# A change to a kernel

A Trainium2 kernel in raw Bass. Each change is traced through the code before it is run; then its result is given, and at the end why.

## The inputs

The reference program's inputs, by name, type and shape:

~~~text
x: float32 [50000, 128]
src: int32 [25000]
dst: int32 [25000]
edge_attr_4: float32 [25000, 4]
edge_attr_8: float32 [25000, 8]
edge_type_8: int32 [25000]
node_vec1: float32 [50000, 1]
node_vec1_n2: float32 [50000, 1]
L0_gnn_W: float32 [128, 128]
L1_gnn_W: float32 [2, 8, 128, 128]
L1_gnn_att_q: float32 [2, 128, 1]
L1_gnn_att_k: float32 [2, 128, 1]
L1_gnn_bias: float32 [2, 128]
L2_gnn_w1_s: float32 [32, 32]
L2_gnn_w1_v: float32 [32, 32]
L2_gnn_Wfc1: float32 [8, 64]
L2_gnn_Wfc2: float32 [64, 128]
L2_gnn_w2_s: float32 [2, 32, 32]
L2_gnn_w2_v: float32 [2, 32, 32]
L3_gnn_ln_g: float32 [128]
L3_gnn_ln_b: float32 [128]
L3_gnn_W1: float32 [128, 128]
L3_gnn_a1s: float32 [4, 32]
L3_gnn_a1d: float32 [4, 32]
L3_gnn_b1: float32 [128]
L3_gnn_W2: float32 [128, 128]
L3_gnn_a2s: float32 [8, 16]
L3_gnn_a2d: float32 [8, 16]
L3_gnn_b2: float32 [128]
L3_gnn_Wu: float32 [256, 128]
L3_gnn_bu: float32 [128]
~~~

## The kernel

This version passes the check below. Parts that the changes do not touch are left out, as marked.

~~~python
from collections import namedtuple
from contextlib import ExitStack
import numpy as np
import concourse.bass as bass
from concourse import mybir
F32 = mybir.dt.float32
F16 = mybir.dt.float16
I32 = mybir.dt.int32
ALU = mybir.AluOpType
ACT = mybir.ActivationFunctionType
AX = mybir.AxisListType
N, D = 50000, 128
E = 25000
P = 128
J = 4
HW = J * P
EP = -(-E // 1024) * 1024
T = EP // P
W = EP // P
EROWS = E // W
HL = 512
NPAD = -(-N // HL) * HL
HR = NPAD // HL
HFULL, HLEFT = N // HL, N % HL
R_ = 8
NREL_LAYERS = 2
MUL, NSC, HID = 32, 8, 64
H1, O1, H2, O2 = 4, 32, 8, 16
NH = H1 + H2
EPS_LN = 1e-5
EPS_SM = 1e-16
BIG = 1e30
# ... lines 33 to 37 left out
class Chain:
    def __init__(self, eng, sem, per=0, g=None):
        self.eng, self.sem, self.per, self.n, self.i, self.g = eng, sem, per, 0, None, g
        self.base = 0
    def turn(self, i):
        if self.i is None:
            self.base = self.n
        else:
            assert self.n == self.per, (self.n, self.per)
        self.n, self.i = 0, i
    def step(self, instruction):
        instruction.then_inc(self.sem, 1)
        self.n += 1
        value = self.n if self.i is None else self.i * self.per + self.n + self.base
        self.eng.wait_ge(self.sem, value)
        if self.g:
            self.eng.sem_inc(self.g.state.waits, 1)
def wait_alone(g, eng, sem, value):
    eng.wait_ge(sem, value)
    eng.sem_inc(g.state.waits, 1)
# ... lines 58 to 61 left out
        self.sems, self.runs, self.waits, self.msg = [], 0, None, None
def edges_copy(nc, g):
    ctx = ExitStack()
    s_pad, s_in, s_copy, s_v, s_flag, s_pe = (g.sem("ec_" + n) for n in ("pad", "in", "copy", "v", "flag", "pe"))
    with ctx:
        sb = lambda n, s, d=F32: ctx.enter_context(nc.sbuf_tensor(n, s, d))
        one = sb("ec_one", [P, 3, W], I32)
        zero = sb("ec_zero", [P, W * NSC])
# ... lines 70 to 115 left out
    ctx = ExitStack()
# ... lines 117 to 119 left out
    s_row, s_taken, s_tri, s_col, s_v, s_place, s_read, s_put = (
        g.sem("ep_" + n) for n in ("row", "taken", "tri", "col", "v", "place", "read", "put"))
    with ctx:
        sb = lambda n, s, d=F32: ctx.enter_context(nc.sbuf_tensor(n, s, d))
        row = sb("ep_row", [P, E])
        part = sb("ep_part", [P, EC], I32)
# ... lines 126 to 135 left out
        def tiles(eng, body):
            with eng.Fori(0, FULL) as i:
                body(i, i * P, P)
            body(FULL, FULL * P, LEFT)
# ... lines 140 to 147 left out
                def body(i, base, n):
                    wait_alone(g, sp, s_read, i + 1)
                    for k, a in enumerate((g.src, g.dst, g.typ)):
                        sp.dma_start(lists[0:n, k:k + 1], a[bass.ds(base, n)].unsqueeze(1)).then_inc(s_col, 16)
                    sp.dma_start(a4[0:n, :], g.attr4[bass.ds(base, n), :]).then_inc(s_col, 16)
                    sp.dma_start(a8[0:n, :], g.attr8[bass.ds(base, n), :]).then_inc(s_col, 16)
# ... lines 154 to 163 left out
                def body(i, base, n):
                    wait_alone(g, pool, s_place, i + 1)
                    wait_alone(g, pool, s_col, i * 80 + 80)
                    for dest, rows in outs:
                        k = 1 if dest is g.dst_s else 0
                        pool.indirect_dma_start(dest, bass.IndirectOffsetOnAxis(ap=place[0:n, k:k + 1], axis=0), rows[0:n, :], None).then_inc(s_put, 16)
                    wait_alone(g, pool, s_put, i * 80 + 80)
                    pool.sem_inc(s_read, 1)
# ... lines 172 to 196 left out
    ctx = ExitStack()
# ... lines 198 to 232 left out
    ctx = ExitStack()
    s_load, s_vec, s_back, s_v, s_wide, s_pe = (g.sem("ei_" + n) for n in ("load", "vec", "back", "v", "wide", "pe"))
# ... lines 235 to 239 left out
        sb = lambda n, s, d=F32: ctx.enter_context(nc.sbuf_tensor(n, s, d))
# ... lines 241 to 246 left out
        back = sb("ei_back_t", [TH, 2, K, P])
# ... lines 248 to 295 left out
    ctx = ExitStack()
    s_v = g.sem("cl_v")
    with ctx:
        has, part, alls = (ctx.enter_context(nc.sbuf_tensor("cl_" + n, [P, T], F32)) for n in ("has", "part", "alls"))
# ... lines 300 to 315 left out
def prelude(nc, g):
    ctx = ExitStack()
    s_ld, s_z, s_zd, s_big, s_bl, s_pe, s_v, s_d, s_w = (g.sem("wt_" + n) for n in ("ld", "z", "zd", "big", "bl", "pe", "v", "d", "w"))
# ... lines 319 to 321 left out
    with ctx:
        sb = lambda n, s, d=F32: ctx.enter_context(nc.sbuf_tensor(n, s, d))
        zero = sb("wt_zero", [P, 3 * P])
# ... lines 325 to 332 left out
        part = sb("nn_partf", [P, 2, 2, T])
# ... lines 334 to 338 left out
        hist, upto, line = (sb("nn_" + n, [HR, HL]) for n in ("hist", "upto", "line"))
        total, first = sb("nn_total", [P, 1]), sb("nn_first", [HR, 1])
# ... lines 341 to 360 left out
        S, V = MUL, 3 * MUL
# ... lines 362 to 479 left out
def stats(v, c, g, x4, st, mv, done):
    for j in range(J):
        last = v.bn_stats(st[:, j, :], x4[:, j, :])
    c.step(last)
    v.sem_inc(g.state.waits, 1)
    for j in range(J):
        last = v.bn_aggr(mv[:, j, :], st[:, j, :])
    last.then_inc(done, 1)
def rstd(a, g, c, mv, rs, done):
    c.step(a.activation(rs[:, :], mv[:, :, 1], ACT.Ln, bias=g.eps_ln[:, :]))
    a.activation(rs[:, :], rs[:, :], ACT.Exp, scale=-0.5).then_inc(done, 1)
def normalise(v, x4, mv, rs, y4, done):
    for j in range(J):
        last = v.tensor_scalar(y4[:, j, :], x4[:, j, :], mv[:, j, 0:1], rs[:, j:j + 1], ALU.subtract, ALU.mult)
    last.then_inc(done, 1)
def transpose4(pe, g, ps, y4, done):
    for j in range(J):
        last = pe.transpose(ps[:, j * P:(j + 1) * P], y4[:, j, :], g.ident[:, :])
    last.then_inc(done, 1)
def four(t):
    return t.rearrange("p (j f) -> p j f", j=J)
class Cut:
    def __init__(self, H):
        self.H, self.size = H, H * HW
        self.full, self.left = EP // self.size, EP % self.size // HW
    def turns(self, h):
        return self.full + (h < self.left)
    def sweep(self, eng, body):
        with eng.Fori(0, self.full) as i:
            body(i, range(self.H))
        if self.left:
            body(self.full, range(self.left))
    def sweep_ahead(self, eng, load, store):
        every, rest = range(self.H), range(self.left)
        load(0, every)
        with eng.Fori(0, self.full - 1) as i:
            load(i + 1, every)
            store(i, every)
        if self.left:
            load(self.full, rest)
        store(self.full - 1, every)
        if self.left:
            store(self.full, rest)
    def now(self, i, h):
        return self.H * i + h + 1 + self.H
    def before(self, i, h):
        return self.H * i + h + 1
    def credit(self, eng, *sems):
        for s in sems:
            eng.sem_inc(s, self.H)
    def span(self, i, h):
        return bass.ds(i * self.size + h * HW, HW)
    def tiles(self, i, h):
        return bass.ds(i * self.H * J + h * J, J)
    def edge_rows(self, a, base, i, h):
        return a[bass.ds(i * self.size + base + h * HW, HW), :].rearrange("(j p) f -> p j f", p=P)
    def row_part(self, a, i, h):
        return a[self.span(i, h)].partition_broadcast(P)
    def allocators(self, nc, ctx, prefix):
        sb = lambda n, s, d=F32: ctx.enter_context(nc.sbuf_tensor(prefix + n, s, d))
        each_part = lambda n, s, d=F32: [sb(f"{n}{h}", s, d) for h in range(self.H)]
        bank = lambda n: [ctx.enter_context(nc.psum_tensor(f"{prefix}{n}{h}", [P, HW], F32)) for h in range(self.H)]
        return sb, each_part, bank
class Block:
    def __init__(self, i, k, unroll):
        self.i, self.k, self.unroll = i, k, unroll
    def slot(self, buffers):
        return self.k % buffers
    def uses(self, buffers):
        return self.i * (self.unroll // buffers) + self.k // buffers
    def now(self):
        return self.i * self.unroll + self.k + 1 + Line.CREDIT
    def back(self, blocks):
        return self.i * self.unroll + self.k + 1 + Line.CREDIT - blocks
    def span(self):
        return bass.ds(self.i * (self.unroll * HW) + self.k * HW, HW)
    def tiles(self):
        return bass.ds(self.i * (self.unroll * J) + self.k * J, J)
    def edge_rows(self, a, first=0):
        return a[bass.ds(self.i * (self.unroll * HW) + (self.k * HW + first), HW), :].rearrange("(j p) f -> p j f", p=P)
    def row_part(self, a):
        return a[self.span()].partition_broadcast(P)
class Line:
    CREDIT = 4
    COUNT = EP // HW
    def __init__(self, unroll, head, lag):
        self.unroll, self.head, self.lag = unroll, head, lag
        self.loops, self.rest = divmod(self.COUNT - head, unroll)
    def credit(self, eng, *sems):
        for s in sems:
            eng.sem_inc(s, self.CREDIT)
    def sweep(self, eng, turn, *chains):
# ... lines 572 to 586 left out
def gather(pool, table, index, dest, done, first=0):
    for j in range(J):
        pool.indirect_dma_start(dest[:, j, :], None, table, bass.IndirectOffsetOnAxis(ap=index[:, j:j + 1], axis=0),
                                element_offset=first).then_inc(done, 16)
class Pair(Block):
    SIZE = 2 * HW
    COUNT = -(-N // SIZE)
    def now(self, m=1):
        return self.i * (2 * self.unroll) + (2 * self.k + m + 1 + 2 * Line.CREDIT)
    def back(self, pairs, m=1):
        return self.i * (2 * self.unroll) + (2 * self.k + m + 1 + 2 * Line.CREDIT - 2 * pairs)
# ... lines 598 to 606 left out
class Braid:
    def __init__(self, unroll, head, loops, lag, blocks):
        self.unroll, self.head, self.loops = unroll, head, loops
        self.turns = max(Pair.COUNT, Line.COUNT if blocks else 0) + lag
        assert head + loops * unroll < Pair.COUNT
    def credit(self, eng, *sems):
        for s in sems:
            eng.sem_inc(s, Line.CREDIT)
# ... lines 615 to 617 left out
    def sweep(self, eng, turn, *chains):
        def fixed(t):
            some = lambda kind, count: lambda lag: kind(0, t - lag, self.unroll) if 0 <= t - lag < count else None
# ... lines 621 to 635 left out
        last = v.bn_stats(st[:, j, :], x8(j))
# ... lines 637 to 639 left out
        last = v.bn_aggr(mv[:, j, :], st[:, j, :])
    last.then_inc(done, 1)
def node_rows(nc, g):
    SLOTS = 6
    braid = Braid(SLOTS, 8, 6, 6, False)
    ctx = ExitStack()
    names = "st bw ya t1 e1 yy zr ss q r2 x1".split()
    ev = events(g, "na_", names)
    s_v, s_p, s_c = g.sem("na_v"), g.sem("na_p"), g.sem("na_c")
    l_x, w_x = ([g.sem(f"na_{n}{k}") for k in range(SLOTS)] for n in ("lx", "wx"))
    w_1 = [g.sem(f"na_w1{k}") for k in range(2)]
    with ctx:
        sb = lambda n, s, d=F32: ctx.enter_context(nc.sbuf_tensor("na_" + n, s, d))
        some = lambda n, count, s: [sb(f"{n}{k}", s) for k in range(count)]
# ... lines 654 to 656 left out
        st = sb("st", [P, 2 * J, 6])
        mv = some("mv", 2, [P, 2 * J, 2])
        bw, ss, q = (some(n, 2, [P, 2 * J]) for n in ("bw", "ss", "q"))
        rs, n2 = (sb(n, [P, 2 * J]) for n in ("rs", "nsq"))
# ... lines 661 to 790 left out
            def turn(pair, _):
                p = pair(2)
                if p:
                    for m in MEMBERS:
                        pe.wait_ge(ev.ya, p.now(m))
                        pe.wait_ge(ev.e1, p.back(1, m))
                        transpose4(pe, g, pT[m], y[:, of(m), :], ev.t1)
                    for m in MEMBERS:
                        pe.wait_ge(ev.e1, p.now(m))
                        pe.wait_ge(ev.zr, p.back(2, m))
                        for j in range(J):
                            last = pe.matmul(pZ[p.slot(2)][m][:, j * P:(j + 1) * P], aT[:, m * J + j, :], g.w0[:, :], start=True, stop=True)
                        last.then_inc(ev.yy, 1)
            braid.sweep(pe, turn)
def layer0_edges(nc, g):
    braid = Braid(4, 6, 10, 4, True)
    ctx = ExitStack()
    ed = events(g, "e0_", "cp ti sc yy ss ssw ri q r2 x1 sx rx yx tx hx pq pe".split())
    nd = events(g, "nb_", "z sz rz nm hh zz sh rh nn t2 e2 o eo u ou fo".split())
    s_v, s_a, s_p, s_0 = g.sem("e0_v"), g.sem("e0_a"), g.sem("e0_p"), g.sem("e0_zero")
    two_sems = lambda n: [g.sem(f"e0_{n}{k}") for k in range(2)]
    l_s, l_k, w_x, w_q, l_n, w_o = (two_sems(n) for n in ("ls", "lk", "wx", "wq", "ln", "wo"))
    l_d = [g.sem(f"e0_ld{k}") for k in range(4)]
    with ctx:
        sb = lambda n, s, d=F32: ctx.enter_context(nc.sbuf_tensor("e0_" + n, s, d))
        some = lambda n, count, s, d=F32: [sb(f"{n}{k}", s, d) for k in range(count)]
        zs, zd = some("zs", 2, [P, J, XZ - Z_AT]), some("zd", 4, [P, J, XZ])
        keep, agg, x1, pq = some("keep", 2, [P, HW]), some("agg", 2, [P, HW]), some("x1", 2, [P, J, P]), some("pq", 2, [R_, HW])
        at_s, at_d = some("at_s", 2, [P, J], I32), some("at_d", 2, [P, J], I32)
# ... lines 820 to 831 left out
        bank = lambda n: ctx.enter_context(nc.psum_tensor("e0_" + n, [P, HW], F32))
        pS, pX, pY = bank("pS"), bank("pX"), [bank("pY0"), bank("pY1")]
# ... lines 834 to 893 left out
        def _(v):
# ... lines 895 to 901 left out
            def turn(pair, edges):
                e1, e2, e3, n1, n2, n3 = edges(1), edges(2), edges(3), pair(1), pair(2), pair(3)
                if e2:
                    at = norm[e2.slot(4)]
# ... lines 906 to 910 left out
                if e1:
                    s = e1.slot(2)
                    v.wait_ge(ed.ti, e1.now())
                    v.wait_ge(l_k[s], 16 * e1.uses(2) + 16)
                    v.wait_ge(ed.yy, e1.back(2))
                    v.wait_ge(ed.sc, e1.back(1))
                    v.tensor_tensor_scan(agg[s][:, :], keep[s][:, :], pS[:, :], agg[1 - s][:, HW - 1:HW], ALU.mult, ALU.add).then_inc(ed.sc, 1)
# ... lines 918 to 925 left out
                if n1:
                    s = n1.slot(2)
                    v.wait_ge(l_n[s], 16 * n1.uses(2) + 16)
                    for m in MEMBERS:
                        v.wait_ge(nd.zz, n1.back(2, m))
                        v.tensor_tensor(z[s][:, of(m), :], xin[s][:, of(m), :], g.b1_rows[:, :].unsqueeze(1).broadcast_to([P, J, P]), ALU.add).then_inc(nd.z, 1)
                    v.wait_ge(nd.z, n1.now())
                    v.wait_ge(nd.nm, n1.one_back(1))
                    pair_stats(v, c, g, lambda j: z[s][:, j, :], stz, mvz, nd.sz)
                if n2:
                    v.wait_ge(nd.hh, n2.now())
                    v.wait_ge(nd.nn, n2.back(1))
# ... lines 938 to 942 left out
                if n2:
                    v.wait_ge(nd.rh, n2.one())
                    for m in MEMBERS:
                        v.wait_ge(nd.t2, n2.back(1, m))
                        normalise(v, hh[:, of(m), :], mvh[:, of(m), :], rh[:, of(m)], n_[:, of(m), :], nd.nn)
                if e2:
# ... lines 949 to 951 left out
                    if e2.k >= 2:
                        v.wait_ge(w_x[s], 16 * e2.uses(2))
                    v.scalar_tensor_tensor(x1[s][:, :, :], zd[e2.slot(4)][:, :, 0:P], 1.0, et[:, :, :], ALU.add, ALU.subtract).then_inc(ed.x1, 1)
                    v.wait_ge(ed.x1, e2.now())
                    stats(v, c, g, x1[s], sx, mx, ed.sx)
                if n1:
                    v.wait_ge(nd.rz, n1.one())
                    v.wait_ge(nd.hh, n1.back(1))
                    v.scalar_tensor_tensor(nm[:, :], mvz[:, :, 0], -1.0, rz[:, :], ALU.mult, ALU.mult).then_inc(nd.nm, 1)
                if n3:
                    s = n3.slot(2)
                    if n3.k >= 2:
                        v.wait_ge(w_o[s], 16 * n3.uses(2))
# ... lines 965 to 968 left out
            braid.sweep(v, turn, c)
        @block.scalar
        def _(a):
            a.preload_act_table_set("natural_log_exp_and_others")
            c = Chain(a, s_a, 6 * braid.unroll)
            braid.credit(a, ed.cp, ed.ss, ed.ri, ed.r2, ed.rx, ed.hx, ed.pe, nd.rz, nd.rh)
            braid.credit_pairs(a, nd.hh, nd.e2, nd.eo)
            def turn(pair, edges):
                e1, e2, e3, n1, n2, n3 = edges(1), edges(2), edges(3), pair(1), pair(2), pair(3)
                if e3:
                    a.wait_ge(ed.sx, e3.now())
                    a.wait_ge(ed.yx, e3.back(1))
                    rstd(a, g, c, mx, rx, ed.rx)
# ... lines 982 to 986 left out
                if n2:
                    s = n2.slot(2)
                    a.wait_ge(nd.nm, n2.one())
                    for m in MEMBERS:
                        a.wait_ge(nd.zz, n2.back(1, m))
                        a.wait_ge(nd.nn, n2.back(1, m))
                        for j in range(m * J, (m + 1) * J):
                            last = a.activation(hh[:, j, :], z[s][:, j, :], ACT.Relu, scale=rz[:, j:j + 1], bias=nm[:, j:j + 1])
                        last.then_inc(nd.hh, 1)
                if e3:
                    a.wait_ge(ed.tx, e3.now())
                    a.wait_ge(ed.pq, e3.back(1))
                    a.activation(hTx[:, :], pX[:, :], ACT.Relu).then_inc(ed.hx, 1)
                if n3:
                    for m in MEMBERS:
# ... lines 1002 to 1004 left out
                        for k in range(2):
                            a.activation(eo[:, m, k, :], pO[m][:, k, :], ACT.Exp, bias=g.b12[:, k:k + 1])
                            last = a.activation(ro[:, m, k, :], pO[m][:, k, :], ACT.Relu, bias=g.b12[:, k:k + 1])
                        last.then_inc(nd.eo, 1)
                if e3:
                    a.wait_ge(ed.pq, e3.now())
                    if e3.k >= 2:
                        a.wait_ge(w_q[e3.slot(2)], 16 * e3.uses(2))
                    a.activation(pq[e3.slot(2)][:, :], pX[0:R_, :], ACT.Copy).then_inc(ed.pe, 1)
                if n2:
                    a.wait_ge(nd.sh, n2.one())
                    a.wait_ge(nd.nn, n2.back(1))
                    rstd(a, g, c, mvh, rh, nd.rh)
# ... lines 1018 to 1025 left out
                if e1:
                    a.wait_ge(l_s[e1.slot(2)], 64 * e1.uses(2) + 64)
                    a.activation(g.by_src[:, e1.tiles(), :], zs[e1.slot(2)][:, :, INFO_AT - Z_AT:], ACT.Copy).then_inc(ed.cp, 1)
                    a.wait_ge(l_d[e1.slot(4)], 64 * e1.uses(4) + 64)
                    a.activation(g.by_dst[:, e1.tiles(), :], zd[e1.slot(4)][:, :, INFO_AT:], ACT.Copy)
# ... lines 1031 to 1036 left out
                if n1:
                    a.wait_ge(nd.sz, n1.one())
                    a.wait_ge(nd.hh, n1.back(1))
                    rstd(a, g, c, mvz, rz, nd.rz)
                if n2:
                    for m in MEMBERS:
                        a.wait_ge(nd.t2, n2.now(m))
                        a.wait_ge(nd.o, n2.back(1, m))
                        a.activation(nT[:, of(m), :], four(pO[m][:, 1, :]), ACT.Identity, scale=g.ln_g[:, :], bias=g.ln_b[:, :]).then_inc(nd.e2, 1)
            braid.sweep(a, turn, c)
        @block.tensor
        def _(pe):
            braid.credit(pe, ed.ti, ed.yy, ed.tx, ed.pq)
            braid.credit_pairs(pe, nd.t2, nd.o, nd.ou)
            pe.wait_ge(s_0, 2)
            def turn(pair, edges):
                e1, e3, n2, n3 = edges(1), edges(3), pair(2), pair(3)
                if e1:
                    s, d = e1.slot(2), e1.slot(4)
                    pe.wait_ge(l_s[s], 64 * e1.uses(2) + 64)
                    pe.wait_ge(ed.sc, e1.back(1))
                    transpose4(pe, g, pS, zs[s][:, :, 0:P], ed.ti)
                    pe.wait_ge(l_d[d], 64 * e1.uses(4) + 64)
# ... lines 1060 to 1066 left out
                if e3:
# ... lines 1068 to 1070 left out
                    pe.wait_ge(ed.hx, e3.now())
                    pe.matmul(pX[0:R_, :], g.wq[:, 0:R_], hTx[:, :], start=True, stop=True).then_inc(ed.pq, 1)
                if n3:
                    for m in MEMBERS:
                        pe.wait_ge(nd.eo, n3.now(m))
                        pe.matmul(pO[m][:, 0, :], ones[0:1, :], bias[0:1, :, :], start=True, stop=False)
                    for m in MEMBERS:
                        pe.wait_ge(nd.u, n3.now(m))
                        for j in range(J):
                            o, cols = pO[m][:, 0, j * P:(j + 1) * P], slice(j * P, (j + 1) * P)
                            pe.matmul(o, ro[:, m, 0, cols], g.wu[:, 0, :], start=False, stop=False)
                            last = pe.matmul(o, ro[:, m, 1, cols], g.wu[:, 1, :], start=False, stop=j == J - 1)
                        last.then_inc(nd.ou, 1)
                if n2:
                    for m in MEMBERS:
                        pe.wait_ge(nd.nn, n2.now(m))
                        pe.wait_ge(nd.eo, n2.back(1, m))
                        transpose4(pe, g, pO[m][:, 1, :], n_[:, of(m), :], nd.t2)
                    for m in MEMBERS:
                        pe.wait_ge(nd.e2, n2.now(m))
                        pe.wait_ge(nd.fo, n2.back(1, m))
                        for k in range(2):
                            last = pe.matmul(pO[m][:, k, :], g.w12[:, k * P:(k + 1) * P], nT[:, of(m), :], start=True, stop=True)
# ... lines 1094 to 1212 stand in the diff
        self.ends, self.whole, self.carry = sb("ends", [P, most]), sb("whole", [P, most]), sb("carry", [P, most])
        self.row_ends, self.row_whole, self.row_carry = (sb(n, [most, P]) for n in ("rowe", "roww", "rowc"))
        self.totals = sb("totals", [P, 3])
        self.ps = ctx.enter_context(nc.psum_tensor(prefix + "ps", [P, 4, P], F32))
        self.ends_done, self.turned, self.row_done, self.back = (g.sem(prefix + n) for n in ("e", "t", "r", "b"))
        self.calls = 0
        self.g = g
    def prepare(self, v, c):
        g = self.g
        v.tensor_reduce(self.totals[:, 0:1], g.keep_w[:, :], AX.X, ALU.min)
        v.tensor_reduce(self.totals[:, 1:2], g.keepneg_w[:, :], AX.X, ALU.add)
        c.step(v.tensor_reduce(self.totals[:, 2:3], g.more_w[:, :], AX.X, ALU.min))
    def scan(self, v, c, kind, K, out, data):
        g, n = self.g, self.calls
        self.calls += 1
        mask, total, op0, op1, zero = dict(sum=(g.keep_w, 0, ALU.mult, ALU.add, 0.0), max=(g.keepneg_w, 1, ALU.add, ALU.max, -BIG),
                                           back=(g.more_w, 2, ALU.mult, ALU.add, 0.0))[kind]
        way = (lambda a: a[:, ::-1]) if kind == "back" else (lambda a: a)
        for k in range(K):
            last = v.tensor_tensor_scan(way(out(k)), way(mask[:, :]), way(data(k)), zero, op0, op1)
        c.step(last)
        end = 0 if kind == "back" else W - 1
        for k in range(K):
# ... lines 1236 to 1238 left out
        v.memset(self.row_carry[0:K, :], zero)
# ... lines 1240 to 1245 left out
        v.tensor_tensor_scan(way(self.row_carry[0:K, to]), way(self.row_whole[0:K, frm]), way(self.row_ends[0:K, frm]),
                             zero, op0, op1).then_inc(self.row_done, 1)
        v.wait_ge(self.back, n + 1)
        c.step(v.tensor_copy(self.carry[:, 0:K], self.ps[:, 2, 0:K]))
        for k in range(K):
            last = v.tensor_tensor_scan(way(out(k)), way(mask[:, :]), way(data(k)), self.carry[:, k:k + 1], op0, op1)
        c.step(last)
    def turns(self, pe, Ks):
        g = self.g
        for n, K in enumerate(Ks):
            pe.wait_ge(self.ends_done, n + 1)
            pe.transpose(self.ps[0:K, 0, :], self.ends[:, 0:K], g.ident[:, :])
            pe.transpose(self.ps[0:K, 1, :], self.whole[:, 0:K], g.ident[:, :]).then_inc(self.turned, 1)
            pe.wait_ge(self.row_done, n + 1)
            pe.matmul(self.ps[:, 2, 0:K], self.row_carry[0:K, :], g.ident[0:K, 0:K], start=True, stop=True).then_inc(self.back, 1)
def wide(a):
    return a.rearrange("(p w) -> p w", w=W)
def each(mask, K):
    return mask[:, :].unsqueeze(1).broadcast_to([P, K, W])
def edge_softmax(nc, g, layer):
    ctx = ExitStack()
    pre = f"s{layer}_"
    s_in, s_v, s_l, s_p, s_out = (g.sem(pre + n) for n in ("in", "v", "l", "p", "out"))
    with ctx:
        sb = lambda n, s: ctx.enter_context(nc.sbuf_tensor(pre + n, s, F32))
        pq, pb = sb("pq", [P, R_, W]), sb("pb", [P, R_, W])
        kq, logit, one, most, tot, al = (sb(n, [P, W]) for n in ("kq", "logit", "one", "most", "tot", "al"))
        seg = Segments(nc, ctx, g, pre, R_)
        block = ctx.enter_context(nc.Block())
        @block.sync
        def _(sp):
            for r in range(R_):
                sp.dma_start(pq[:, r, :], wide(g.pq_s[r, :])).then_inc(s_in, 16)
            sp.dma_start(kq[:, :], wide(g.kq_s)).then_inc(s_in, 16)
            sp.wait_ge(s_out, 1)
            sp.dma_start(wide(g.alpha_s), al[:, :]).then_inc(s_p, 16)
            sp.wait_ge(s_p, 16)
        @block.vector
        def _(v):
            c = Chain(v, s_v)
            seg.prepare(v, c)
            v.wait_ge(s_in, 16 * (R_ + 1))
            c.step(v.tensor_tensor(pq[:, :, :], pq[:, :, :], each(g.last_w, R_), ALU.mult))
            seg.scan(v, c, "back", R_, lambda k: pb[:, k, :], lambda k: pq[:, k, :])
            for r in range(R_):
                last = v.scalar_tensor_tensor(pq[:, r, :], g.typ_w[:, :], float(r), pb[:, r, :], ALU.is_equal, ALU.mult)
            c.step(last)
            for r in range(R_):
                c.step(v.tensor_tensor(kq[:, :], kq[:, :], pq[:, r, :], ALU.add))
            c.step(v.scalar_tensor_tensor(logit[:, :], kq[:, :], 0.2, kq[:, :], ALU.mult, ALU.max))
# ... lines 1296 to 1312 left out
        def _(pe):
            seg.turns(pe, (R_, 1, 1, 1, 1))
def aggregate(nc, g, layer):
    by = Cut(4)
    H = by.H
    ctx = ExitStack()
    pre = f"g{layer}_"
    ev = events(g, pre, "wt sc hT tr ro pq pe".split())
    s_0 = g.sem(pre + "zero")
    l_a, l_k, l_x, w_r, w_q = ([g.sem(f"{pre}{n}{h}") for h in range(H)] for n in ("la", "lk", "lx", "wr", "wq"))
    with ctx:
        sb, each_part, bank = by.allocators(nc, ctx, pre)
        al, keep, wt, agg, hT = (each_part(n, [P, HW]) for n in ("al", "keep", "wt", "agg", "hT"))
        rows = each_part("rows", [P, J, P])
        if layer:
            x1 = each_part("x1", [P, J, P])
        else:
            pq = each_part("pq", [R_, HW])
        pT, pQ = bank("pT"), bank("pQ")
        table, first = (g.h_tab, 0) if layer == 0 else (g.tab, N)
        block = ctx.enter_context(nc.Block())
        @block.sync
        def _(sp):
            def load(i, part):
                for h in part:
                    wait_alone(g, sp, ev.sc, by.before(i, h))
                    sp.dma_start(al[h][:, :], by.row_part(g.alpha_s, i, h)).then_inc(l_a[h], 16)
                    sp.dma_start(keep[h][:, :], by.row_part(g.keep_s, i, h)).then_inc(l_k[h], 16)
                    if layer:
                        wait_alone(g, sp, ev.ro, by.before(i, h))
                        sp.dma_start(x1[h][:, :, :], by.edge_rows(g.tab, N, i, h)).then_inc(l_x[h], 16)
            def store(i, part):
                for h in part:
                    wait_alone(g, sp, ev.ro, by.now(i, h))
                    sp.dma_start(by.edge_rows(table, first, i, h), rows[h][:, :, :]).then_inc(w_r[h], 16)
                    if not layer:
                        wait_alone(g, sp, ev.pe, by.now(i, h))
                        sp.dma_start(g.pq_s[:, by.span(i, h)], pq[h][:, :]).then_inc(w_q[h], 16)
            by.sweep_ahead(sp, load, store)
            for h in range(H):
                sp.wait_ge(w_r[h], 16 * by.turns(h))
                if not layer:
                    sp.wait_ge(w_q[h], 16 * by.turns(h))
        @block.vector
        def _(v):
            by.credit(v, ev.wt, ev.sc)
            v.memset(agg[H - 1][:, HW - 1:HW], 0.0).then_inc(s_0, 1)
            v.wait_ge(s_0, 1)
            if layer:
                by.credit(v, ev.ro)
            def body(i, part):
                for h in part:
                    v.wait_ge(l_a[h], 16 * i + 16)
                    v.tensor_tensor(wt[h][:, :], g.state.msg[:, by.span(i, h)], al[h][:, :], ALU.mult).then_inc(ev.wt, 1)
                for h in part:
                    v.wait_ge(ev.wt, by.now(i, h))
                    v.wait_ge(l_k[h], 16 * i + 16)
                    v.wait_ge(ev.hT, by.before(i, h))
                    v.wait_ge(ev.sc, by.now(i, h) - 1)
                    v.tensor_tensor_scan(agg[h][:, :], keep[h][:, :], wt[h][:, :], agg[h - 1][:, HW - 1:HW], ALU.mult, ALU.add).then_inc(ev.sc, 1)
# ... lines 1373 to 1380 left out
        def _(a):
# ... lines 1382 to 1384 left out
            def body(i, part):
                for h in part:
                    a.wait_ge(ev.sc, by.now(i, h))
                    a.wait_ge(ev.tr, by.before(i, h))
                    if not layer:
                        a.wait_ge(ev.pq, by.before(i, h))
                    a.activation(hT[h][:, :], agg[h][:, :], ACT.Relu, bias=g.b1_col[:, layer:layer + 1]).then_inc(ev.hT, 1)
# ... lines 1392 to 1401 left out
        def _(pe):
            by.credit(pe, ev.tr, ev.pq)
            def body(i, part):
                for h in part:
                    pe.wait_ge(ev.hT, by.now(i, h))
                    pe.wait_ge(ev.ro, by.before(i, h))
                    transpose4(pe, g, pT[h], four(hT[h][:, :]), ev.tr)
                    if layer == 0:
                        pe.wait_ge(ev.pe, by.before(i, h))
                        pe.matmul(pQ[h][0:R_, :], g.wq[:, R_:2 * R_], hT[h][:, :], start=True, stop=True).then_inc(ev.pq, 1)
            by.sweep(pe, body)
def interaction(nc, g):
    by = Cut(4)
    H = by.H
    ctx = ExitStack()
    names = "xx st rs ys ts hT ff at ac hd si hi ww wc y4 mm tm mc ll sc tb x3".split()
    ev = events(g, "i_", names)
    s_v, s_a, s_p, s_0 = (g.sem("i_" + n) for n in ("v", "a", "p", "zero"))
    l_s, l_8, l_4, l_k, l_x, w_x = ([g.sem(f"i_{n}{h}") for h in range(H)] for n in ("ls", "l8", "l4", "lk", "lx", "wx"))
    c_in = float(1 / np.sqrt(NSC))
    V3 = 3 * MUL
    with ctx:
        sb, each_part, bank = by.allocators(nc, ctx, "i_")
        raw, x, y, x2, x3, ws = (each_part(n, [P, J, P]) for n in ("raw", "x", "y", "x2", "x3", "ws"))
        a8, a4, ya = each_part("a8", [P, J, NSC]), each_part("a4", [P, J, 4]), each_part("ya", [P, J, 4])
        st, mv, rs, nohas, vd = each_part("st", [P, J, 6]), each_part("mv", [P, J, 2]), each_part("rs", [P, J]), each_part("nohas", [P, J]), each_part("vd", [P, J])
        keep, hT, agg = each_part("keep", [P, HW]), each_part("hT", [P, HW]), each_part("agg", [P, HW])
# ... lines 1429 to 1431 left out
        at_s = each_part("at_s", [P, J], I32)
# ... lines 1433 to 1436 left out
        def _(sp):
            def load(i, part):
                for h in part:
                    wait_alone(g, sp, ev.at, by.before(i, h))
                    sp.dma_start(a8[h][:, :, :], by.edge_rows(g.attr8_s, 0, i, h)).then_inc(l_8[h], 16)
                    wait_alone(g, sp, ev.y4, by.before(i, h))
                    sp.dma_start(a4[h][:, :, :], by.edge_rows(g.attr4_s, 0, i, h)).then_inc(l_4[h], 16)
                    wait_alone(g, sp, ev.sc, by.before(i, h))
                    sp.dma_start(keep[h][:, :], by.row_part(g.keep_s, i, h)).then_inc(l_k[h], 16)
                for h in part:
                    wait_alone(g, sp, ev.x3, by.before(i, h))
                    sp.dma_start(x2[h][:, :, :], by.edge_rows(g.tab, N, i, h)).then_inc(l_x[h], 16)
            def store(i, part):
                for h in part:
                    wait_alone(g, sp, ev.x3, by.now(i, h))
                    sp.dma_start(by.edge_rows(g.tab, N + EP, i, h), x3[h][:, :, :]).then_inc(w_x[h], 16)
# ... lines 1453 to 1456 left out
        def _(pool):
            c = Chain(pool, s_p, H, g)
            def body(i, part):
                c.turn(i)
                for h in part:
                    wait_alone(g, pool, ev.xx, by.before(i, h))
                    c.step(pool.tensor_copy(at_s[h][:, :], g.row_x[:, by.tiles(i, h)]))
                    gather(pool, g.tab[0:N + EP, :], at_s[h], raw[h], l_s[h])
            by.sweep(pool, body)
        @block.vector
        def _(v):
# ... lines 1468 to 1471 left out
            def body(i, part):
                c.turn(i)
                for h in part:
                    tiles = by.tiles(i, h)
# ... lines 1476 to 1489 left out
                for h in part:
                    tiles = by.tiles(i, h)
# ... lines 1492 to 1500 left out
                    ys = ya[h][:, :, 0:1]
# ... lines 1502 to 1519 left out
                for h in part:
                    tiles = by.tiles(i, h)
# ... lines 1522 to 1530 left out
        def _(a):
# ... lines 1532 to 1534 left out
            def body(i, part):
# ... lines 1536 to 1564 left out
        def _(pe):
            by.credit(pe, ev.ts, ev.ff, ev.at, ev.hd, ev.ww, ev.tm, ev.ll, ev.tb)
            def body(i, part):
# ... lines 1568 to 1605 left out
def gat_rows(nc, g):
    by = Cut(3)
    H = by.H
    ctx = ExitStack()
    names = "xx st rs nm hh sh rh ys ts nT at ae ba nd".split()
    ev = [events(g, f"q{s}_", names) for s in range(2)]
    s_v, s_a, s_p = (g.sem("q_" + n) for n in ("v", "a", "p"))
    l_s, w_a, w_n, w_b = ([[g.sem(f"q{s}_{n}{h}") for h in range(H)] for s in range(2)] for n in ("ls", "wa", "wn", "wb"))
    with ctx:
        sb, each_part, bank = by.allocators(nc, ctx, "q_")
# ... lines 1616 to 1618 left out
        st, mv, sh, mh = side("st", [P, J, 6]), side("mv", [P, J, 2]), side("sh", [P, J, 6]), side("mh", [P, J, 2])
        rs, rh, nm = side("rs", [P, J]), side("rh", [P, J]), side("nm", [P, J])
# ... lines 1621 to 1623 left out
        at_s = each_part("at_s", [P, J], I32)
# ... lines 1625 to 1627 left out
        turns = lambda part: [(s, h) for s in range(2) for h in part]
        @block.sync
        def _(sp):
            def load(i, part):
                for h in part:
                    wait_alone(g, sp, ev[1].ba, by.before(i, h))
                    wait_alone(g, sp, ev[1].hh, by.before(i, h))
                    sp.dma_start(raw[1][h][:, :, :], by.edge_rows(g.tab, N + EP, i, h)).then_inc(l_s[1][h], 16)
            def store(i, part):
                for h in part:
                    wait_alone(g, sp, ev[1].ba, by.now(i, h))
                    sp.dma_start(by.edge_rows(g.base_s, 0, i, h), base[h][:, :, :]).then_inc(w_b[1][h], 16)
                for h in part:
                    wait_alone(g, sp, ev[1].nT, by.now(i, h))
                    sp.dma_start(g.ndt_s[:, by.span(i, h)], ndT[h][:, :]).then_inc(w_n[1][h], 16)
                for s, h in turns(part):
                    wait_alone(g, sp, ev[s].ae, by.now(i, h))
                    rows = g.att_s[0:NH, :] if s == 0 else g.att_s[NH:3 * NH, :]
                    sp.dma_start(rows[:, by.span(i, h)], att[s][h][:, :]).then_inc(w_a[s][h], 16)
# ... lines 1647 to 1678 left out
        def _(v):
# ... lines 1680 to 1682 left out
            def body(i, part):
                c.turn(i)
                for s, h in turns(part):
                    if s == 0:
                        tiles = by.tiles(i, h)
# ... lines 1688 to 1709 left out
        def _(a):
# ... lines 1711 to 1714 left out
            def body(i, part):
# ... lines 1716 to 1743 left out
        def _(pe):
            for s in range(2):
                by.credit(pe, ev[s].ts, ev[s].at)
            def body(i, part):
                for s, h in turns(part):
                    pe.wait_ge(ev[s].ys, by.now(i, h))
                    pe.wait_ge(ev[s].ae, by.before(i, h))
                    transpose4(pe, g, pT[s][h], y[s][h], ev[s].ts)
                for s, h in turns(part):
                    wait_alone(g, pe, ev[s].nT, by.now(i, h))
                    wait_alone(g, pe, ev[s].ae, by.before(i, h))
                    rhs = ndT[h][:, :] if s else g.state.msg[:, by.span(i, h)]
                    M = (s + 1) * NH
                    pe.matmul(pA[s][h][0:M, :], g.wa[:, 0:M], rhs, start=True, stop=True).then_inc(ev[s].at, 1)
            by.sweep(pe, body)
def head_softmax(nc, g):
    ctx = ExitStack()
    s_in, s_v, s_l, s_p, s_out = (g.sem("h_" + n) for n in ("in", "v", "l", "p", "out"))
    with ctx:
        sb = lambda n, s: ctx.enter_context(nc.sbuf_tensor("h_" + n, s, F32))
        a_, b_, c_ = sb("a", [P, 3 * NH, W]), sb("b", [P, 2 * NH, W]), sb("c", [P, NH, W])
        part = lambda t, n: t[:, n * NH:(n + 1) * NH, :]
# ... lines 1766 to 1813 left out
def gat_out(nc, g):
    line = Line(2, 4, 2)
    ctx = ExitStack()
    names = "px cs co ps wt sc po wo v eo u ou ot".split()
    ev = events(g, "o_", names)
    s_p, s_0 = g.sem("o_p"), g.sem("o_zero")
    l_a, l_k, l_n, l_b, w_o = ([g.sem(f"o_{n}{k}") for k in range(2)] for n in ("la", "lk", "ln", "lb", "wo"))
    with ctx:
        sb = lambda n, s, d=F32: ctx.enter_context(nc.sbuf_tensor("o_" + n, s, d))
# ... lines 1823 to 1827 left out
        pX = ctx.enter_context(nc.psum_tensor("o_pX", [P, 4, HW], F32))
        pA, pB = (ctx.enter_context(nc.psum_tensor("o_" + n, [P, 2, HW], F32)) for n in ("pA", "pB"))
        block = ctx.enter_context(nc.Block())
        part = lambda t, k: t[32 * k:32 * k + NH, :]
# ... lines 1832 to 1855 left out
            def turn(at):
                b = at(2)
                if b:
                    s = b.slot(2)
                    if b.k >= 2:
                        wait_alone(g, pool, w_o[s], b.uses(2) * 64)
                    c.step(pool.tensor_copy(at_o[s][:, :], g.put[:, b.tiles()]))
                    wait_alone(g, pool, ev.ot, b.now())
                    for j in range(J):
                        pool.indirect_dma_start(g.out, bass.IndirectOffsetOnAxis(ap=at_o[s][:, j:j + 1], axis=0), base[s][:, j, :], None,
                                                bounds_check=N - 1, oob_is_err=False).then_inc(w_o[s], 16)
# ... lines 1867 to 1962 left out
def shared(nc, ctx, inputs):
    state = State()
    def sem(name):
        state.sems.append(nc.alloc_semaphore(name=name))
        return state.sems[-1]
    sb = lambda n, s, d=F32: ctx.enter_context(nc.sbuf_tensor(n, s, d))
# ... lines 1969 to 1993 left out
    outer, g.state.sems = g.state.sems, []
    g.state.runs += 1
    g.state.waits = g.sem(f"waits{g.state.runs}")
# ... lines 1997 to 1999 left out
    g.state.sems = outer
def gnn(nc, inputs, out):
    ctx = ExitStack()
# ... lines 2003 to 2007 left out
    with nc.sbuf_tensor("msg", [P, EP], F32) as msg:
        g.state.msg = msg
        for layer in range(NREL_LAYERS):
# ... lines 2011 to 2015 left out
        g.state.msg = msg
# ... lines 2017 to 2042 left out
~~~

## The check

Each version is built for the chip and then run in the instruction-level simulator with its race detector on. The run must end, and the outputs must be finite and agree with the reference within bounds. A version can fail by a data race, a semaphore race, a deadlock, NaN or inf, wrong values, a read of memory that it has not written, or a refusal by the build. The simulator fills memory that was never written with NaN and refuses most reads of bytes that still belong to an earlier tile.

## Change 1, to the kernel above

~~~diff
--- before.py
+++ after.py
@@ -1094,119 +1094,148 @@
                         last.then_inc(nd.o, 1)
             braid.sweep(pe, turn)
 def relations(nc, g, layer):
-    by = Cut(4)
-    H = by.H
+    line = Line(4, 10, 6)
     ctx = ExitStack()
     names = "st rs ys ts hT mk mm om kq ke".split()
     pre = f"r{layer}_"
     ev = events(g, pre, names)
     s_v, s_a, s_p = g.sem(pre + "v"), g.sem(pre + "a"), g.sem(pre + "p")
-    l_s, l_t, w_k = ([g.sem(f"{pre}{n}{h}") for h in range(H)] for n in ("ls", "lt", "wk"))
+    l_s, l_t = ([g.sem(f"{pre}{n}{k}") for k in range(4)] for n in ("ls", "lt"))
+    w_k, s_0 = g.sem(pre + "wk"), g.sem(pre + "zero")
     table, index = (g.tab[0:N + EP, :], g.row_x) if layer == 0 else (g.h_tab, g.row_h)
+    GROUP = 4
+    def mask(b, r, back=0):
+        return b.i * (R_ * b.unroll) + (R_ * (b.k - back + Line.CREDIT) + r + 1)
+    def ends_group(b):
+        return b.k % GROUP == GROUP - 1 or (isinstance(b.i, int) and b.k == line.COUNT - 1)
+    def group(b):
+        return b.i + (b.k // GROUP + 1)
+    def members(b):
+        first = b.k - b.k % GROUP
+        return [Block(b.i, k, b.unroll) for k in range(first, b.k + 1)]
     with ctx:
-        sb, each_part, bank = by.allocators(nc, ctx, pre)
-        xs, y = each_part("xs", [P, J, P]), each_part("y", [P, J, P])
-        hT, typ = each_part("hT", [P, HW]), each_part("typ", [P, HW])
-        NM = 4
-        masked = sb("masked", [P, NM, HW])
-        at_s = each_part("at_s", [P, J], I32)
-        st, mv, rs = each_part("st", [P, J, 6]), each_part("mv", [P, J, 2]), each_part("rs", [P, J])
-        kq = each_part("kq", [1, HW])
-        pM = bank("pM")
-        pS = pK = bank("pS")
+        sb = lambda n, s, d=F32: ctx.enter_context(nc.sbuf_tensor(pre + n, s, d))
+        some = lambda n, count, s, d=F32: [sb(f"{n}{k}", s, d) for k in range(count)]
+        xs, typ, at_s = some("xs", 4, [P, J, P]), some("typ", 4, [P, HW]), some("at_s", 4, [P, J], I32)
+        y, hT = some("y", 2, [P, J, P]), some("hT", 2, [P, HW])
+        masked = sb("masked", [P, R_, HW])
+        st, mv, rs = sb("st", [P, J, 6]), some("mv", 2, [P, J, 2]), some("rs", 2, [P, J])
+        kq, recent = sb("kq", [P, HW]), some("recent", GROUP, [P, HW])
+        bank = lambda n: ctx.enter_context(nc.psum_tensor(pre + n, [P, HW], F32))
+        pM, pS, pK = [bank(f"pM{k}") for k in range(2)], [bank(f"pS{k}") for k in range(2)], bank("pK")
         block = ctx.enter_context(nc.Block())
         @block.sync
         def _(sp):
-            def load(i, part):
-                for h in part:
-                    wait_alone(g, sp, ev.mk, (i * H + h + 1) * R_)
-                    sp.dma_start(typ[h][:, :], by.row_part(g.vec_s[5, :], i, h)).then_inc(l_t[h], 16)
-            def store(i, part):
-                for h in part:
-                    wait_alone(g, sp, ev.ke, by.now(i, h))
-                    sp.dma_start(g.kq_s[by.span(i, h)].unsqueeze(0), kq[h][:, :]).then_inc(w_k[h], 16)
-            by.sweep_ahead(sp, load, store)
-            for h in range(H):
-                sp.wait_ge(w_k[h], 16 * by.turns(h))
+            def turn(at):
+                b = at(0)
+                if b:
+                    wait_alone(g, sp, ev.mk, mask(b, R_ - 1, 4))
+                    sp.dma_start(typ[b.slot(4)][:, :], b.row_part(g.vec_s[5, :])).then_inc(l_t[b.slot(4)], 16)
+                d = at(6)
+                if d and ends_group(d):
+                    wait_alone(g, sp, ev.ke, group(d))
+                    for n, m in enumerate(members(d)):
+                        sp.dma_start(g.kq_s[m.span()].unsqueeze(0), kq[32 * n:32 * n + 1, :]).then_inc(w_k, 16)
+            line.sweep(sp, turn)
+            sp.wait_ge(w_k, 16 * line.COUNT)
         @block.gpsimd
         def _(pool):
-            c = Chain(pool, s_p, H, g)
-            def body(i, part):
-                c.turn(i)
-                for h in part:
-                    wait_alone(g, pool, ev.ys if layer == 0 else ev.ts, by.before(i, h))
-                    c.step(pool.tensor_copy(at_s[h][:, :], index[:, by.tiles(i, h)]))
-                    gather(pool, table, at_s[h], xs[h], l_s[h])
-            by.sweep(pool, body)
+            c = Chain(pool, s_p, line.unroll, g)
+            def turn(at):
+                b = at(0)
+                if b:
+                    s = b.slot(4)
+                    wait_alone(g, pool, ev.ys if layer == 0 else ev.ts, b.back(4))
+                    c.step(pool.tensor_copy(at_s[s][:, :], index[:, b.tiles()]))
+                    gather(pool, table, at_s[s], xs[s], l_s[s])
+            line.sweep(pool, turn, c)
         @block.vector
         def _(v):
-            by.credit(v, ev.st, ev.ys)
-            v.sem_inc(ev.mk, H * R_)
-            c = Chain(v, s_v, H if layer == 0 else 0)
-            def body(i, part):
-                c.turn(i)
-                if layer == 0:
-                    for h in part:
-                        v.wait_ge(l_s[h], 64 * i + 64)
-                        stats(v, c, g, xs[h], st[h], mv[h], ev.st)
-                    for h in part:
-                        v.wait_ge(ev.rs, by.now(i, h))
-                        v.wait_ge(ev.ts, by.before(i, h))
-                        normalise(v, xs[h], mv[h], rs[h], y[h], ev.ys)
-                for h in part:
-                    v.wait_ge(ev.hT, by.now(i, h))
-                    v.wait_ge(l_t[h], 16 * i + 16)
+            line.credit(v, ev.st, ev.ys)
+            v.sem_inc(ev.mk, R_ * Line.CREDIT)
+            v.memset(pK[:, :], 0.0).then_inc(s_0, 1)
+            c = Chain(v, s_v, line.unroll if layer == 0 else 0)
+            def turn(at):
+                n1, n2, d = at(1), at(2), at(3)
+                if n2 and layer == 0:
+                    s = n2.slot(2)
+                    v.wait_ge(ev.rs, n2.now())
+                    v.wait_ge(ev.ts, n2.back(2))
+                    normalise(v, xs[n2.slot(4)], mv[s], rs[s], y[s], ev.ys)
+                if n1 and layer == 0:
+                    v.wait_ge(l_s[n1.slot(4)], 64 * n1.uses(4) + 64)
+                    v.wait_ge(ev.ys, n1.back(2))
+                    stats(v, c, g, xs[n1.slot(4)], st, mv[n1.slot(2)], ev.st)
+                if d:
+                    v.wait_ge(ev.hT, d.now())
+                    v.wait_ge(l_t[d.slot(4)], 16 * d.uses(4) + 16)
                     for r in range(R_):
-                        n = h * R_ + r
-                        v.wait_ge(ev.mm, i * H * R_ + n + 1)
-                        v.scalar_tensor_tensor(masked[:, n % NM, :], typ[h][:, :], float(r), hT[h][:, :], ALU.is_equal,
+                        v.wait_ge(ev.mm, mask(d, r, 1))
+                        v.scalar_tensor_tensor(masked[:, r, :], typ[d.slot(4)][:, :], float(r), hT[d.slot(2)][:, :], ALU.is_equal,
                                                ALU.mult).then_inc(ev.mk, 1)
-            by.sweep(v, body)
+            line.sweep(v, turn, c)
         @block.scalar
         def _(a):
             a.preload_act_table_set("natural_log_exp_and_others")
-            c = Chain(a, s_a, H)
-            by.credit(a, ev.rs, ev.hT, ev.om, ev.ke)
-            def body(i, part):
-                if layer == 0:
-                    c.turn(i)
-                    for h in part:
-                        a.wait_ge(ev.st, by.now(i, h))
-                        rstd(a, g, c, mv[h], rs[h], ev.rs)
-                for h in part:
-                    a.wait_ge(ev.ts, by.now(i, h))
-                    a.wait_ge(ev.mk, (i * H + h + 1) * R_)
-                    a.activation(hT[h][:, :], pS[h][:, :], ACT.Relu).then_inc(ev.hT, 1)
-                for h in part:
-                    wait_alone(g, a, ev.mm, (i * H + h + 1) * R_ + NM)
-                    a.activation(g.state.msg[:, by.span(i, h)], pM[h][:, :], ACT.Copy).then_inc(ev.om, 1)
-                for h in part:
-                    a.wait_ge(ev.kq, by.now(i, h))
-                    a.wait_ge(w_k[h], 16 * i)
-                    a.activation(kq[h][:, :], pK[h][0:1, :], ACT.Copy).then_inc(ev.ke, 1)
-            by.sweep(a, body)
+            c = Chain(a, s_a, line.unroll if layer == 0 else 0)
+            line.credit(a, ev.rs, ev.hT, ev.om)
+            def turn(at):
+                d = at(4)
+                if d:
+                    a.wait_ge(ev.mm, mask(d, R_ - 1))
+                    a.activation(g.state.msg[:, d.span()], pM[d.slot(2)][:, :], ACT.Copy)
+                    a.wait_ge(ev.kq, group(d))
+                    a.activation(recent[d.slot(GROUP)][:, :], pM[d.slot(2)][:, :], ACT.Copy).then_inc(ev.om, 1)
+                b = at(1)
+                if b and layer == 0:
+                    s = b.slot(2)
+                    a.wait_ge(ev.st, b.now())
+                    a.wait_ge(ev.ys, b.back(2))
+                    rstd(a, g, c, mv[s], rs[s], ev.rs)
+                b = at(2)
+                if b:
+                    a.wait_ge(ev.ts, b.now())
+                    a.wait_ge(ev.mk, mask(b, R_ - 1, 2))
+                    a.activation(hT[b.slot(2)][:, :], pS[b.slot(2)][:, :], ACT.Relu).then_inc(ev.hT, 1)
+                b = at(5)
+                if b and ends_group(b):
+                    a.wait_ge(ev.kq, group(b) + 1)
+                    if b.k >= GROUP:
+                        a.wait_ge(w_k, b.i * (16 * GROUP) + 16 * GROUP * (b.k // GROUP))
+                    a.activation(kq[:, :], pK[:, :], ACT.Copy).then_inc(ev.ke, 1)
+            line.sweep(a, turn, c)
         @block.tensor
         def _(pe):
-            by.credit(pe, ev.ts, ev.kq)
-            pe.sem_inc(ev.mm, NM)
-            def body(i, part):
-                for h in part:
+            line.credit(pe, ev.ts)
+            pe.sem_inc(ev.kq, 1)
+            pe.wait_ge(s_0, 1)
+            pe.sem_inc(ev.mm, R_ * Line.CREDIT)
+            def turn(at):
+                b = at(2)
+                if b:
+                    s = b.slot(2)
                     if layer == 0:
-                        pe.wait_ge(ev.ys, by.now(i, h))
+                        pe.wait_ge(ev.ys, b.now())
                     else:
-                        pe.wait_ge(l_s[h], 64 * i + 64)
-                    pe.wait_ge(ev.ke, by.before(i, h))
-                    transpose4(pe, g, pS[h], y[h] if layer == 0 else xs[h], ev.ts)
-                for h in part:
-                    pe.wait_ge(ev.om, by.before(i, h))
+                        pe.wait_ge(l_s[b.slot(4)], 64 * b.uses(4) + 64)
+                    pe.wait_ge(ev.hT, b.back(2))
+                    transpose4(pe, g, pS[s], y[s] if layer == 0 else xs[b.slot(4)], ev.ts)
+                b = at(3)
+                if b:
+                    s = b.slot(2)
+                    pe.wait_ge(ev.om, b.back(2))
                     for r in range(R_):
-                        n = h * R_ + r
-                        pe.wait_ge(ev.mk, (i + 1) * H * R_ + n + 1)
-                        pe.matmul(pM[h][:, :], g.wr[:, layer * R_ + r, :], masked[:, n % NM, :], start=(r == 0), stop=(r == R_ - 1)).then_inc(ev.mm, 1)
-                for h in part:
-                    wait_alone(g, pe, ev.om, by.now(i, h))
-                    pe.matmul(pK[h][0:1, :], g.att_k[:, layer:layer + 1], g.state.msg[:, by.span(i, h)], start=True, stop=True).then_inc(ev.kq, 1)
-            by.sweep(pe, body)
+                        pe.wait_ge(ev.mk, mask(b, r))
+                        pe.matmul(pM[s][:, :], g.wr[:, layer * R_ + r, :], masked[:, r, :], start=(r == 0), stop=(r == R_ - 1)).then_inc(ev.mm, 1)
+                b = at(5)
+                if b and ends_group(b):
+                    pe.wait_ge(ev.om, b.now())
+                    if b.k >= GROUP:
+                        pe.wait_ge(ev.ke, b.i + b.k // GROUP)
+                    for n, m in enumerate(members(b)):
+                        last = pe.matmul(pK[32 * n:32 * n + 1, :], g.att_k[:, layer:layer + 1], recent[n][:, :], start=True, stop=True)
+                    last.then_inc(ev.kq, 1)
+            line.sweep(pe, turn)
 class Segments:
     def __init__(self, nc, ctx, g, prefix, most):
         sb = lambda n, s: ctx.enter_context(nc.sbuf_tensor(prefix + n, s, F32))
~~~

### Trace

1. The diff is one hunk, in `relations`.
- Header: `Cut(4)` becomes `Line(4, 10, 6)`; `w_k` becomes one semaphore; new `s_0`, `mask`, `ends_group`, `group`, `members`.
- Buffers: `xs`, `typ`, `at_s` 4 slots; `y`, `hT`, `mv`, `rs` 2; one `st`; `masked` 8 planes; `kq` [P, HW]; four `recent`; PSUM `pM` 2, `pS` 2, `pK` 1.
- Sync: `typ` load at lag 0, `kq` stores at lag 6.
- GpSimd: gather at lag 0.
- Vector: memset of `pK`; lags 1, 2, 3.
- Scalar: lags 4, 1, 2, 5; new copy into `recent`.
- Tensor: lags 2, 3, 5; grouped `pK` matmuls.

2. Counts. EP = 25600, COUNT = 50, `divmod(40, 4)` = 10 loops, rest 0. The body of `Line.sweep` is left out. Write B = 4i + k for the block number. Then `mask` = 8(B − back + 4) + r + 1, and `group` = B//4 + 1 for k ≥ 0. If loop turns are t = 4i + 10..13, lag 6 gives k ≥ 4. Groups end at B = 3, 7, ..., 47 and 49, 13 in all. In the loop k stays small, so B = 49 is recognised only in fixed turns. Block 49 at lag 5 and 6 falls in turns 54 and 55, after loop turns 10..49.

3. Space and legality. PSUM takes 5 banks of 8. SBUF per partition in KiB: xs 8, typ 8, y 4, hT 4, masked 16, kq 2, recent 8, about 50. The old set was 4×8 + 8 + 8 = 48, so growth is small. The Trainium skill, "TensorE: Matmul & The Clock Gate", allows output start partitions 0, 32, 64 and 96, and `pK[32 * n:32 * n + 1, :]` uses exactly these. The fp32 vector memset into PSUM is a 4-byte write.

4. Is all of `pK` written before `a.activation(kq[:, :], pK[:, :], ACT.Copy)`? `v.memset(pK[:, :], 0.0).then_inc(s_0, 1)` comes first. Tensor waits `s_0 >= 1` before any matmul, and scalar waits `ev.kq >= group + 1`, which is 2 for group 1: credit 1 plus the first matmul group. The order is transitive. Each matmul has `start=True` in its own quadrant. The final group writes n = 0, 1 and stores only rows 0 and 32.

5. `ev.mk` and `ev.mm`, each with credit 32. Block B, relation r raises each to 32 + 8B + r + 1 = `mask(b, r)`.
- Vector overwrites `masked[:, r]` after `mm >= mask(d, r, 1)`: 25..32 for B = 0 (credit), 33 for B = 1, r = 0, which is block 0's matmul.
- The `typ` load waits `mask(b, 7, 4)` = 8B + 8; B = 4 needs 40, block 0's last mask.
- The `hT` write waits `mask(b, 7, 2)`, so block B−2's masks are done.
All three reuses are guarded.

6. Layer-0 statistics. Does the single `st` get overwritten early? Between block B−1's `bn_aggr` and block B's `bn_stats`, vector waits only `l_s` and `ev.ys >= back(2)`. No wait names `ev.st`. This is a write after read on one engine. The Trainium skill, "PSUM — Partial Sum Buffer", states that the VectorE queue is strict FIFO. The measured hazard on the VectorE page is read after write, which `c.step` covers inside `stats`. For B−1 ≥ 1, normalise of B−1 precedes stats B in the same turn and waits `ev.rs`, which follows `ev.st` of B−1, so that closes it. For B = 1, turn 2 has n2 = 0, with the same chain. It is fully ordered.
- `mv` slot: readers are `rstd` and normalise of B−2. `ev.ys` of B−2 follows both.
- `rs` is guarded by `ev.ys back(2)`, and `y` by `ev.ts back(2)`.
- `xs` and `at_s` wait `ys`/`ts back(4)`; `l_s` is per slot, 64 per use.

7. `pS` is rewritten after `ev.hT back(2)`. `pM` is rewritten after `ev.om back(2)`. That increment now sits on the second of two scalar reads of `pM`, on a FIFO queue. The `msg` write has no increment of its own, and no reader of `msg` remains inside this phase.

8. `recent[B % 4]`: scalar waits `ev.kq >= group(d)`. B = 4 needs 2, which is group 1's matmuls. Tensor reads after `ev.om >= b.now()` for the group's last block. Each earlier block's copy had its own increment, so all four are complete.

9. Is there a cycle? Scalar's turn 8 (d = 4) waits on `mm` of block 4 (tensor turn 7) and `kq >= 2` (tensor turn 8, third part). Tensor's turn 8 needs:
- ys 6: vector turn 8, which needs rs 6 from scalar turn 7;
- hT 4 (scalar turn 6) and om 3 (scalar turn 7);
- mk 5: vector turn 8. Its stats of 7 need `l_s`, and gather 7 waits ys 3. Its masks need hT 5 (scalar turn 7), mm 4, and typ 5.
None of these needs scalar's turn 8. Sync's turn 9 loads typ 9, then waits `ke >= 1` from scalar's turn 8, whose other waits are st 7, ts 6 and mk 4, all reachable. Scalar's turn 12 needs `w_k >= 64`, issued in sync's turn 9. No deadlock shows.

10. `pK` reuse: `ev.ke >= B//4`, so B = 7 waits 1, group 1's copy. In the loop, lag 5 gives k ≥ 5, so `b.k >= GROUP` holds.

11. The shared `w_k`. Can different increments meet a wait? The Trainium skill, "DMA: Bandwidth & Descriptors", warns that partial counts mislead when DMAs in flight share a semaphore. Scalar waits 64·(B//4): 64 at B = 7, 768 at B = 49. Group g's stores are issued only after `ke >= g`, which follows scalar's wait for 64(g−1). So when scalar waits for 64g, only groups up to g can have been issued, and 64g is their full total. The final wait is 16·50 = 800 = 12·64 + 32. Every wait is on a complete sum. The old per-part `w_k` waits are replaced by these.

12. Values: `kq_s[m.span()]` gets row 32n, the product of `att_k` with `recent[n]`, where n = k % 4 = B % 4. That equals the old product with block B's `msg`.

13. Chains: `per` = 4 for GpSimd, and for vector and scalar in layer 0, one step per block. In layer 1 both are 0. How `sweep` turns chains and numbers loop blocks is left out.

14. No fault follows from the printed lines. The riskiest new access is the whole-bank copy of `pK` into `kq` while its stores share `w_k`. It is closed by `a.wait_ge(w_k, ...)` at full group totals, and by `pe.wait_ge(ev.ke, b.i + b.k // GROUP)`. The residual risk lies in the builder accepting partition 96 and in the unseen sweep. The forecast is a pass.

Verdict before the run: it passes the check (chance of passing: 72 in 100).

### Result

The version passed the check. It also gave the right result on a Trainium2 chip.

## Why change 1 passed

A near version read memory that it had not written, or went out of bounds:

~~~text
RuntimeError: Attempt to read data for psum tensor r0_pK (id: 22) accessed memory that's potentially conflicting with
  - e0_pO0 (line 834, 
~~~

From that version to this one:

~~~diff
--- before.py
+++ after.py
@@ -1102,5 +1102,5 @@
     s_v, s_a, s_p = g.sem(pre + "v"), g.sem(pre + "a"), g.sem(pre + "p")
     l_s, l_t = ([g.sem(f"{pre}{n}{k}") for k in range(4)] for n in ("ls", "lt"))
-    w_k = g.sem(pre + "wk")
+    w_k, s_0 = g.sem(pre + "wk"), g.sem(pre + "zero")
     table, index = (g.tab[0:N + EP, :], g.row_x) if layer == 0 else (g.h_tab, g.row_h)
     GROUP = 4
@@ -1154,4 +1154,5 @@
             line.credit(v, ev.st, ev.ys)
             v.sem_inc(ev.mk, R_ * Line.CREDIT)
+            v.memset(pK[:, :], 0.0).then_inc(s_0, 1)
             c = Chain(v, s_v, line.unroll if layer == 0 else 0)
             def turn(at):
@@ -1208,4 +1209,5 @@
             line.credit(pe, ev.ts)
             pe.sem_inc(ev.kq, 1)
+            pe.wait_ge(s_0, 1)
             pe.sem_inc(ev.mm, R_ * Line.CREDIT)
             def turn(at):
~~~

The matmuls write only rows 0, 32, 64 and 96 of `pK`, through `pK[32 * n:32 * n + 1, :]`, but `a.activation(kq[:, :], pK[:, :], ACT.Copy)` reads all 128 partitions. The deciding rule is the checker's, and the message shows it applied: most reads of bytes that still belong to an earlier tensor are refused, this copy's among them. The near version had no memset, so the other 124 partitions of `r0_pK` still belonged to `e0_pO0` of an earlier phase. The message names both tensors but not the instruction. The copy into `kq` is the only printed read of `pK`.

`v.memset(pK[:, :], 0.0).then_inc(s_0, 1)` writes the whole bank under its own name. `pe.wait_ge(s_0, 1)` puts the `pK` matmuls after it, which also keeps the two engines off the bank together, as the Trainium skill, "PSUM — Partial Sum Buffer", requires. The copy waits `ev.kq >= group(b) + 1`, which is 2 for the first group: the credit plus the first matmul group. The old code needed no memset, because it copied only `pK[h][0:1, :]`, the row its matmul wrote.

The stores take only rows `32 * n` of `kq`, so the stale rows would likely not reach the output on a chip (not run).

The trace in hindsight. The forecast was right. Step 4 decided it: it asked who writes all of `pK` before the whole-bank copy and followed `s_0` through tensor to `ev.kq >= 2`. One sentence of step 6 is false: between the two stats, vector does not wait only on `l_s` and `ev.ys`, since the mask loop's waits and normalise's waits on `ev.rs` and `ev.ts` also stand there; the same step then uses `ev.rs`, so its conclusion holds. Step 9's list of scalar's other waits in turn 8 omits `ev.ys` of block 5, which vector's turn 7 supplies, so no cycle was missed. Step 14 named that copy as the riskiest access but closed it with the reuse waits, not the memset whose absence failed the near version. Steps 2, 9, 10 and 13 rested on the left-out body of `Line.sweep`, including the assumed loop turns 10..49. The result settles both open doubts: the build accepts an output at partition 96, and the sweep's numbering fits the waits.

To carry over. When a change widens a PSUM read beyond the rows its matmuls write, check that the remaining partitions are written under the new tensor's name, and that a semaphore chain orders that write before both the matmuls and the first read.
